# A change to a kernel

A Trainium2 kernel in raw Bass. Each change is traced through the code before it is run; then its result is given, and at the end why.

## The inputs

From the reference program:

~~~python
kernel_name = 'mk_adj_preln_d2_adj_r2_c246d4'
~~~

The reference program's inputs, by name, type and shape:

~~~text
x: float32 [32, 256, 512]
adj: float32 [256, 256]
L0_gnn_W_lang: float32 [512, 512]
L0_gnn_W_grav: float32 [512, 512]
L0_gnn_W_V: float32 [512, 512]
L0_gnn_W_O: float32 [512, 512]
L0_gnn_gate_logit: float32 []
L0_gnn_log_sigma: float32 []
L1_gnn_bias: float32 [512]
~~~

## The kernel

This version passes the check below. Parts that the changes do not touch are left out, as marked.

~~~python
from contextlib import ExitStack
import concourse.bass as bass
from concourse import mybir
F32 = mybir.dt.float32
F32R = mybir.dt.float32r
ALU = mybir.AluOpType
ACT = mybir.ActivationFunctionType
P = 128
LN_EPS = 1e-5
EPS = 1e-8
def adjacency_block(nc, x, adj, w_lang_t, w_grav_t, w_v, w_o_t, gate_logit, log_sigma, bias, out):
    B, N, D = x.shape
    DC = D // P
    NC = N // P
    GP = 2
    C = GP * NC
    PAIRS = B // GP
    assert (D, N) == (512, 256) and PAIRS % 2 == 0 and PAIRS >= 4 and DC == C == 4
    x_pairs = x.rearrange("(p g) (k r) d -> p r (g k) d", g=GP, r=P)
    out_pairs = out.rearrange("(p g) (k r) d -> p r (g k) d", g=GP, r=P)
    with ExitStack() as ctx:
        def sb(name, shape, dt=F32):
            return ctx.enter_context(nc.sbuf_tensor(name, shape, dt))
        def hi_lo(name, shape):
            return [sb(name + "_hi", shape, F32R), sb(name + "_lo", shape, F32R)]
        def sem(name):
            return ctx.enter_context(nc.semaphore(name))
        ring = [ctx.enter_context(nc.psum_tensor(f"ring{j}", [P, 512], F32)) for j in range(3)]
        rows = ctx.enter_context(nc.psum_tensor("rows", [P, GP, N], F32))
        gram = [[ctx.enter_context(nc.psum_tensor(f"gram{b}{k}", [P, 2, N], F32)) for k in range(NC)] for b in range(GP)]
        flat = lambda bank: bank[:].rearrange("p k n -> p (k n)")
        k_turned = [gram[b][0] for b in range(GP)]
        L, G = 0, 1
        PLACES = [(name, j) for name in ("yl_lo", "yg_lo", "x1_ready", "v_lo") for j in range(4)]
        TURNS_AND_OUTPUTS = [("hT_lo", 0), ("hT_lo", 1), ("out_ready", 0), ("hT_lo", 2), ("out_ready", 1), ("hT_lo", 3),
                             ("out_ready", 2), ("out_ready", 3)]
        H_TURNED = {0: (gram[0][0], 0), 1: (gram[0][1], 0), 3: (gram[1][0], 1)}
        PLACES += [place for place in TURNS_AND_OUTPUTS if place[0] != "hT_lo" or place[1] not in H_TURNED]
        Y_SPARE = {("yl_lo", 3): (gram[1][1], ("hT_lo", DC, 0, DC)), ("yg_lo", 1): (gram[0][1], ("hT_lo", DC, 0, 2)),
                   ("yg_lo", 3): (gram[1][1], ("yl_lo", DC, 0, DC))}
        PLACES = [place for place in PLACES if place not in Y_SPARE]
        assert len(PLACES) % 3 == 0
        def place_of(name, j):
            return PLACES.index((name, j))
# ... lines 45 to 57 left out
        x1 = sb("x1", [P, C, D])
# ... lines 59 to 72 left out
        def col(name, n=C, dt=F32):
            return sb("c_" + name, [P, n], dt)
# ... lines 75 to 86 left out
        names = """wait_carrier ld_x_0 ld_x_1 ld_x_2 ld_x_3 x_moved ld_adj ld_small ld_l_0 ld_l_1
            ld_g_0 ld_g_1 ld_bias ld_wv ld_wo st_out_0 st_out_1 st_out_2 st_out_3
            c_inexact mm_inexact c_ident c_ones c_mask c_adj2 c_exp c_col
            mm_wt_l mm_wt_g wn_l_hi wn_l_lo wn_g_hi wn_g_lo mm_a_l mm_a_g a_l_hi a_l_lo a_g_hi a_g_lo
            a_l_twice a_g_twice mm_low_l mm_low_g a_l_low a_g_low
            c_wv_hi c_wv_lo c_wo_hi c_wo_lo mm_wvo c_vo_hi c_vo_lo c_vo_half
            stat0 var0 rstd0 norm0 h_ready mm_t hT_hi hT_lo
            mm_yl yl_hi yl_lo mm_yg yg_hi yg_lo mm_v v_hi v_lo
            mm_q q_copied mm_s dg_l dg_g nrm_c rn_ready mm_bcl kl_mask kl_sum
            mm_bcg sqb y_lin y_dist kg_exp kg_sum
            col_l col_g kg_scaled k_ready mm_kt kT_hi kT_lo
            mm_o x1_ready stat1 var1 rstd1 norm1 h1_f h1_hi h1_lo x1_bias mm_l out_ready
            kl_scaled h1_f_pool x_biased out_staged late_out last_out""".split()
        S = {n: sem(n) for n in names}
        KIND = "lg"
        def after(eng, name, per, p, n):
            value = per * p + n
            if isinstance(value, int) and value <= 0:
                return
            eng.wait_ge(S[name], value)
        def standing_alone(eng):
            eng.sem_inc(S["wait_carrier"], 1)
        f = lambda t: t.bitcast(F32)
        def pairs(eng, one_pair, last_pair):
            one_pair(0, 0, first=True)
            later_pairs(eng, one_pair, last_pair)
        def later_pairs(eng, one_pair, last_pair):
            with eng.Fori(0, (PAIRS - 2) // 2) as turn:
                one_pair(2 * turn + 1, 1)
                one_pair(2 * turn + 2, 0)
            last_pair()
        def ring_bank(name, j):
            if name == "hT_lo" and j in H_TURNED:
                return flat(H_TURNED[j][0])
            if (name, j) in Y_SPARE:
                return flat(Y_SPARE[name, j][0])
            return ring[place_of(name, j) % 3][:]
        GRAMS = [flat(gram[b][k]) for b in range(GP) for k in range(NC)]
        turned_bank = [ring[0][:], ring[1][:], ring[2][:], flat(rows)]
        low_banks = [(ring[0][:], ring[1][:]), (ring[2][:], flat(rows))]
        def low_place(kind, j):
            if j == 3:
                return low_banks[kind][0][:, 0:3 * P]
            return low_banks[kind][1][:, (j - 1) * P:(2 * j - 1) * P]
        WARM = 7
        LAST = PAIRS - 1
        ATTEND_LAST = [(flat(gram[1][1]), ("y_lin", GP, LAST, 2)), (ring_bank("v_lo", 1), ("v_lo", C, LAST, 2)),
                       (flat(rows), ("kl_sum", C, LAST, NC)), (flat(gram[0][0]), ("kT_lo", GP, LAST, 1))]
        CONVOLVE_BEFORE = [(flat(gram[0][1]), ("kl_sum", C, LAST, C)), (ring_bank("v_lo", 2), ("v_lo", C, LAST, 3)),
# ... lines 136 to 138 left out
        x_last, out_last = x_in[LAST % 2], x_in[1 - LAST % 2]
        h_last, h1s_last = q_sb, [y[a][:, 0] for a in range(2)]
        def is_last(q):
            return isinstance(q, int) and q == LAST
        def x1_of(q):
            return x_last if is_last(q) else x1
        def h_of(q):
            return h_last if is_last(q) else h
        def affine_h1(eng, q, cs=range(C), half=0, done="h1_f"):
            after(eng, "norm1", 1, q, half + 1)
            standing_alone(eng)
            for c in cs:
                eng.tensor_scalar(h_of(q)[:, c, :], x1_of(q)[:, c, :], rs1[:, c:c + 1], nm1[:, c:c + 1],
                                  ALU.mult, ALU.add).then_inc(S[done], 1)
        block = ctx.enter_context(nc.Block())
        @block.sync
        def _(sp):
            def load(p, par, c):
                sp.dma_start(x_in[par][:, c, :], x_pairs[p][:, c, :]).then_inc(S[f"ld_x_{c}"], 16)
            by_rows = lambda w: w.rearrange("(c r) e -> r c e", r=P)
            for kind, w in ((L, w_lang_t), (G, w_grav_t)):
                for half in range(2):
                    e = slice(half * N, (half + 1) * N)
                    sp.dma_start(raw[kind][:, :, e], by_rows(w)[:, :, e]).then_inc(S[f"ld_{KIND[kind]}_{half}"], 16)
            for c in range(C):
                load(0, 0, c)
            sp.dma_start(adj_raw[:], by_rows(adj)).then_inc(S["ld_adj"], 16)
            sp.dma_start(raw_v[:], by_rows(w_v)).then_inc(S["ld_wv"], 16)
            sp.dma_start(raw_o[:], by_rows(w_o_t)).then_inc(S["ld_wo"], 16)
            sp.dma_start(bias_b[:], bias.unsqueeze(0).broadcast_to([P, D])).then_inc(S["ld_bias"], 16)
            sp.dma_start(scal[:, GATE:GATE + 1], gate_logit.to_broadcast([P, 1])).then_inc(S["ld_small"], 16)
            sp.dma_start(scal[:, LSIG:LSIG + 1], log_sigma.to_broadcast([P, 1])).then_inc(S["ld_small"], 16)
            sp.wait_ge(S["c_wv_lo"], DC)
            for c in range(C):
                load(1, 1, c)
            def store(q, c):
                after(sp, "out_ready", C, q + 1, c + 1)
                sp.dma_start(out_pairs[q][:, c, :], x1_of(q)[:, c, :]).then_inc(S[f"st_out_{c}"], 16)
            def one_pair(p, par, first=False):
                if not first:
                    for c in range(C):
                        after(sp, "x_moved", C, p - 1, c + 1)
                        load(p + 1, 1 - par, c)
                    for c in range(C):
                        store(p - 1, c)
            def last_pair():
                before = LAST - 1
                def store_last(made, n, q, c, src):
                    sp.wait_ge(S[made], n)
                    sp.dma_start(out_pairs[q][:, c, :], src[:, c, :]).then_inc(S[f"st_out_{c}"], 16)
                store(before, 0)
                store(before, 1)
                store_last("late_out", 1, before, 2, x1)
                store_last("last_out", 1, LAST, 0, out_last)
                store_last("late_out", 2, before, 3, x1)
                for c in (1, 2, 3):
                    store_last("last_out", c + 1, LAST, c, out_last)
            pairs(sp, one_pair, last_pair)
            for c in range(C):
                sp.wait_ge(S[f"st_out_{c}"], 16 + 16 * PAIRS)
        @block.tensor
        def _(pe):
            def product(dst, lhs, rhs, terms, then=None, passes=((0, 0), (0, 1), (1, 0))):
                for t in range(terms):
                    for a, b in passes:
                        mm = pe.matmul(dst, lhs(a, t), rhs(b, t), start=(t == 0 and (a, b) == passes[0]),
                                       stop=(t == terms - 1 and (a, b) == passes[-1]))
                if then is not None:
                    mm.then_inc(S[then], 1)
            def bank(reader, j, p, prior=None):
                place = place_of(reader, j)
                name, j = PLACES[(place - 3) % len(PLACES)]
                ahead = {"hT_lo": 1, "x1_ready": -1}.get(name, 0)
                if prior is not None:
                    after(pe, *prior)
                elif place >= 3 or not isinstance(p, int) or p > 0:
                    after(pe, name, 4, p + ahead - (place < 3), j + 1)
                return ring[place % 3][:]
            def turn_weights(kind, j):
                pe.wait_ge(S[f"ld_{KIND[kind]}_{j // 2}"], 16)
                if kind == G:
                    pe.wait_ge(S["wn_l_lo"], j + 1)
                for c in range(DC):
                    mm = pe.transpose(turned_bank[j][:, c * P:(c + 1) * P], raw[kind][:, c, j * P:(j + 1) * P], ident[:])
                mm.then_inc(S["mm_wt_" + KIND[kind]], 1)
# ... lines 224 to 234 left out
            def form_low(kind):
                pe.wait_ge(S[f"a_{KIND[kind]}_hi"], DC)
                pe.wait_ge(S["wn_g_lo"], 4 if kind == G else 2)
                for j in range(1, DC):
                    for i in range(j):
                        mm = pe.transpose(low_place(kind, j)[:, i * P:(i + 1) * P],
                                          f(a_form[kind][0][:, i, j * P:(j + 1) * P]), ident[:])
                    mm.then_inc(S["mm_low_" + KIND[kind]], 1)
            def turn_h_chunk(p, j):
                if j == 0:
                    after(pe, "h_ready", C, p + 1, C)
                if j in H_TURNED:
                    dst, b = flat(H_TURNED[j][0]), H_TURNED[j][1]
                    after(pe, "kl_mask", GP, p, b + 1)
                    after(pe, "y_lin", GP, p, b + 1)
                else:
                    dst = bank("hT_lo", j, p)
                for c in range(C):
                    mm = pe.transpose(dst[:, c * P:(c + 1) * P], h[:, c, j * P:(j + 1) * P], ident[:])
                mm.then_inc(S["mm_t"], 1)
            def project_y(p, kind, js=range(DC)):
                for j in js:
# ... lines 257 to 274 left out
                    mm.then_inc(S[f"mm_y{KIND[kind]}"], 1)
            def project_v(p, js, first):
                for j in js:
                    dst = bank("v_lo", j, p, ("c_vo_lo", 0, 0, DC) if first and j < 3 else None)
                    product(dst, lambda a, t: hT[a][:, t, j * P:(j + 1) * P], lambda b, t: w_vo[b][:, t, :], DC, "mm_v",
                            ((0, 0), (0, 1), (1, 2)))
            def gram_products(p, b, ks=range(NC)):
                after(pe, "yl_lo", DC, p, DC)
                after(pe, "yg_lo", DC, p, DC)
                after(pe, "hT_lo", DC, p, DC)
                after(pe, "kT_lo", GP, p - 1, b + 1)
                at = slice(b * N, (b + 1) * N)
                for k in ks:
                    c = NC * b + k
                    product(gram[b][k][:], lambda a, t: hT[a][:, t, c * P:(c + 1) * P], lambda a, t: y[a][:, :, t, at], DC, "mm_q")
            def mirror(p, b):
                after(pe, "q_copied", C, p, NC * (b + 1))
                for k in range(NC):
                    for kind in (G, L):
                        for j in range(NC):
                            at = kind * N + k * P
                            mm = pe.matmul(gram[b][k][:, kind, j * P:(j + 1) * P], q_sb[:, NC * b + j, at:at + P], ident[:],
                                           is_transpose=True, start=False, stop=True, skip_group_check=True)
                mm.then_inc(S["mm_s"], 1)
            def spread(column, done, dst=[rows[:, b, :] for b in range(GP)], bs=range(GP)):
                for b in bs:
                    for k in range(NC):
                        c = NC * b + k
                        mm = pe.transpose(dst[b][:, k * P:(k + 1) * P], column[:, c:c + 1].to_broadcast([P, P]), ident[:])
                mm.then_inc(S[done], 1)
            def spread_squares(p, first=False):
                if first:
                    pe.wait_ge(S["c_inexact"], 2)
                after(pe, "kl_sum", C, p - 1, C)
                after(pe, "dg_g", C, p, C)
                spread(sq, "mm_bcg")
            def spread_norms(p):
                after(pe, "sqb", 1, p, 1)
                after(pe, "rn_ready", 1, p, 1)
                spread(rn, "mm_bcl")
            def spread_squares_last(b):
                if b == 0:
                    after(pe, "kl_sum", C, LAST - 1, C)
                else:
                    after(pe, "kl_mask", GP, LAST, 1)
                    after(pe, "y_lin", GP, LAST, 1)
                after(pe, "dg_g", C, LAST, NC * (b + 1))
                spread(sq, "mm_bcg", last_sq, (b,))
            def spread_norms_last(b):
                after(pe, "sqb", 1, LAST, b + 1)
                after(pe, "rn_ready", 1, LAST, b + 1)
                spread(rn, "mm_bcl", last_rn, (b,))
            def turn_k_last(b):
                after(pe, "kg_scaled", C, LAST, NC * (b + 1))
                after(pe, "kl_scaled", C, 0, NC * (b + 1))
                for m in range(NC):
                    for k in range(NC):
                        dst = k_turned[b][:, m, k * P:(k + 1) * P]
                        pe.transpose(dst, kg[b][:, k, m * P:(m + 1) * P], ident[:])
                        mm = pe.matmul(dst, kl[b][:, k, m * P:(m + 1) * P], ident[:], is_transpose=True, start=False, stop=True,
                                       skip_group_check=True)
                mm.then_inc(S["mm_kt"], 1)
            def turn_k(q, bs=range(GP)):
                for b in bs:
                    after(pe, "k_ready", GP, q, b + 1)
                    after(pe, "hT_lo", DC, q + 1, 4 if b else 1)
                    for m in range(NC):
                        for k in range(NC):
                            mm = pe.transpose(k_turned[b][:, m, k * P:(k + 1) * P], kl[b][:, k, m * P:(m + 1) * P], ident[:])
                    mm.then_inc(S["mm_kt"], 1)
# ... lines 345 to 355 left out
            def convolve(p, j, passes):
                b, m = divmod(j, NC)
                if is_last(p):
                    dst, read = CONVOLVE_BEFORE[j]
                    after(pe, *read)
                else:
                    dst = bank("out_ready", j, p)
                after(pe, "h1_lo", C, p - 1, NC * (b + 1))
                product(dst, lambda a, t: adj2[a][:, t, m * P:(m + 1) * P], lambda a, t: h1s[a][:, NC * b + t, :], NC, "mm_l", passes)
# ... lines 365 to 375 left out
            def one_pair(p, par, first=False, passes=None):
                if first:
                    project_y(p, L, (0, 1))
                    pe.wait_ge(S["a_g_low"], DC - 1)
                    project_y(p, L, (2, 3))
                    pe.wait_ge(S["c_inexact"], 1)
                    pe.matmul(flat(rows), ones_r[:], inexact, start=True, stop=True).then_inc(S["mm_inexact"], 1)
                    pe.wait_ge(S["a_g_lo"], DC)
                    pe.wait_ge(S["a_g_twice"], DC - 1)
                    project_y(p, G)
                    pe.wait_ge(S["c_wv_lo"], DC)
                    pe.wait_ge(S["c_wo_lo"], DC)
                    for j in range(DC):
                        dst = bank("x1_ready", j, p, ("c_vo_lo", 0, 0, 1) if j == 3 else None)
                        product(dst, lambda a, t: wv_s[a][:, t, j * P:(j + 1) * P], lambda b, t: wo_s[b][:, t, :], DC, "mm_wvo")
                else:
                    project_y(p, L)
                    project_y(p, G, (0, 1, 2))
                    turn_k(p - 1)
                    project_y(p, G, (3,))
                    attend(p)
                gram_products(p, 0)
                gram_products(p, 1)
                mirror(p, 0)
                if first:
                    pe.wait_ge(S["c_vo_half"], DC)
                project_v(p, (0,), first)
                mirror(p, 1)
                project_v(p, (1,), first)
                spread_squares(p, first)
                project_v(p, (2,), first)
                spread_norms(p)
                project_v(p, (3,), first)
                for name, j in TURNS_AND_OUTPUTS:
                    if name == "hT_lo":
                        turn_h_chunk(p, j)
                    elif not first:
                        convolve(p, j, passes)
            def last_pair(passes):
                before = LAST
                project_y(LAST, L)
                project_y(LAST, G, (0, 1, 2))
                turn_k(LAST - 1)
                project_y(LAST, G, (3,))
                attend(before)
                gram_products(LAST, 0)
                gram_products(LAST, 1, (0,))
                mirror(LAST, 0)
                gram_products(LAST, 1, (1,))
                spread_squares_last(0)
                mirror(LAST, 1)
                project_v(LAST, (0,), False)
                spread_norms_last(0)
                spread_squares_last(1)
                project_v(LAST, (1,), False)
                spread_norms_last(1)
                project_v(LAST, (2,), False)
                turn_k_last(0)
                project_v(LAST, (3,), False)
                attend(PAIRS, (0,))
                turn_k_last(1)
                attend(PAIRS, (1, 2, 3))
                for j in range(C):
                    convolve(before, j, passes)
                for j in range(C):
                    convolve_last(j, passes)
# ... lines 442 to 471 left out
            def later(passes):
                later_pairs(pe, lambda p, par: one_pair(p, par, passes=passes), lambda: last_pair(passes))
# ... lines 474 to 480 left out
        def _(act):
            def round_hi(dst, src, done):
                act.activation(dst, src, ACT.Copy).then_inc(S[done], 1)
            def split_hi(p, made, place, dst, done, js=range(4)):
                for j in js:
                    after(act, made, 4, p, j + 1)
                    round_hi(dst[:, j, :], ring_bank(place, j), done)
            def split_y(p, kind, js):
                n = KIND[kind]
                split_hi(p, f"mm_y{n}", f"y{n}_lo", y[0][:, kind], f"y{n}_hi", js)
            def halve(p, made, bank, js=range(DC)):
                for j in js:
                    after(act, made, DC, p, j + 1)
                    act.activation(hT[0][:, j, :], bank(j), ACT.Copy, scale=0.5).then_inc(S["hT_hi"], 1)
            def normalise_h(p, par):
                after(act, "norm0", 1, p, 1)
                after(act, "mm_t", DC, p - 1, DC)
                if not (isinstance(p, int) and p < 2):
                    after(act, "h1_lo", C, p - 2, C)
                for c in range(C):
                    act.activation(h[:, c, :], x_in[par][:, c, :], ACT.Relu, bias=nm0[:, c:c + 1],
                                   scale=rs0[:, c:c + 1]).then_inc(S["h_ready"], 1)
            def normalise_h1(q, cs=range(C)):
                after(act, "norm1", 1, q, 1)
                for c in cs:
                    act.activation(h1s[0][:, c, :], x1[:, c, :], ACT.Relu, bias=nm1[:, c:c + 1],
                                   scale=rs1[:, c:c + 1]).then_inc(S["h1_hi"], 1)
            def normalise_h1_last(b):
                after(act, "norm1", 1, LAST, b + 1)
                for c in range(NC * b, NC * b + NC):
                    h1 = dict(bias=nm1[:, c:c + 1], scale=rs1[:, c:c + 1])
                    act.activation(h1s_last[0][:, c, :], x_last[:, c, :], ACT.Relu, **h1).then_inc(S["h1_hi"], 1)
                    if b == 0:
                        act.activation(h_last[:, c, :], x_last[:, c, :], ACT.Relu, **h1).then_inc(S["h1_f"], 1)
            def copy_q(p, cs):
                for c in cs:
                    after(act, "mm_q", C, p, c + 1)
                    act.activation(q_sb[:, c, :], GRAMS[c], ACT.Copy).then_inc(S["q_copied"], 1)
            def copy_sq_rows(p):
                after(act, "mm_bcg", 1, p, 1)
                act.activation(sq_b[:], rows[:], ACT.Copy).then_inc(S["sqb"], 1)
            def copy_sq_last(b):
                after(act, "mm_bcg", 1, LAST, b + 1)
                act.activation(sq_b[:, b, :], last_sq[b], ACT.Copy).then_inc(S["sqb"], 1)
            def scale_l_last(b):
                after(act, "col_l", 4, LAST, 4 * (b + 1))
                for k in range(NC):
                    c = NC * b + k
                    act.activation(kl[b][:, k, :], kl[b][:, k, :], ACT.Copy, scale=fac_l[:, c:c + 1]).then_inc(S["kl_scaled"], 1)
            def stage_before(c):
                after(act, "mm_l", C, LAST - 1, c + 1)
                act.activation(h[:, c, :], CONVOLVE_BEFORE[c][0], ACT.Copy).then_inc(S["out_staged"], 1)
            def clamp_distance(q, b):
                after(act, "y_lin", GP, q, b + 1)
                for k in range(NC):
                    c = NC * b + k
                    act.activation(kg[b][:, k, :], kg[b][:, k, :], ACT.Relu, bias=sq[:, c:c + 1]).then_inc(S["y_dist"], 1)
            def gauss(q, b):
                after(act, "y_dist", C, q, NC * (b + 1))
                act.activation(kg[b][:], kg[b][:], ACT.Exp, scale=scal[:, NEG_INV:NEG_INV + 1]).then_inc(S["kg_exp"], 1)
            def scale_g(q, b):
                after(act, "col_g", 3 * GP, q, 3 * (b + 1))
                for k in range(NC):
                    c = NC * b + k
                    act.activation(kg[b][:, k, :], kg[b][:, k, :], ACT.Copy, scale=fac_g[:, c:c + 1]).then_inc(S["kg_scaled"], 1)
            def kernel_hi(q, bs=range(GP)):
                for b in bs:
                    after(act, "mm_kt", GP, q, b + 1)
                    round_hi(kT[b][0][:], k_turned[b][:], "kT_hi")
            def turned_weights_hi(kind, js=range(DC)):
                for j in js:
                    act.wait_ge(S["mm_wt_" + KIND[kind]], j + 1)
                    round_hi(wn[kind][0][:, j, :], turned_bank[j], f"wn_{KIND[kind]}_hi")
            def raw_hi(dst, src, loaded, done, cs=range(DC)):
                act.wait_ge(S[loaded], 16)
                for c in cs:
                    round_hi(dst[0][:, c, :], src[:, c, :], done)
            def form_hi(kind, rows_of_a):
                for i in rows_of_a:
                    act.wait_ge(S["mm_a_" + KIND[kind]], i + 1)
                    round_hi(a_form[kind][0][:, i, i * P:D], GRAMS[i][:, i * P:D], f"a_{KIND[kind]}_hi")
            def form_low(kind):
                for j in range(1, DC):
                    act.wait_ge(S["mm_low_" + KIND[kind]], max(j, 2))
                    round_hi(a_form[kind][0][:, j, 0:j * P], low_place(kind, j), f"a_{KIND[kind]}_low")
# ... lines 566 to 588 left out
            def kernel_and_y(p):
                q = p - 1
                split_y(p, L, (0, 1))
                scale_g(q, 0)
                split_y(p, L, (2,))
                scale_g(q, 1)
                split_y(p, L, (3,))
                split_y(p, G, (0, 1, 2))
                kernel_hi(q)
                split_y(p, G, (3,))
            def one_pair(p, par, first=False):
                if first:
                    first_pair()
                else:
                    kernel_and_y(p)
                    copy_q(p, (0,))
                    normalise_h1(p - 1)
                    copy_q(p, (1, 2, 3))
                normalise_h(p + 1, 1 - par)
                split_hi(p, "mm_v", "v_lo", v[0], "v_hi", (0, 1))
                copy_sq_rows(p)
                clamp_distance(p, 0)
                clamp_distance(p, 1)
                split_hi(p, "mm_v", "v_lo", v[0], "v_hi", (2,))
                gauss(p, 0)
                gauss(p, 1)
                split_hi(p, "mm_v", "v_lo", v[0], "v_hi", (3,))
                halve(p + 1, "mm_t", lambda j: ring_bank("hT_lo", j))
            def last_pair():
                v_hi = lambda j: split_hi(LAST, "mm_v", "v_lo", v[0], "v_hi", (j,))
                kernel_and_y(LAST)
                copy_q(LAST, (0,))
                normalise_h1(LAST - 1, (0, 1))
                copy_q(LAST, (1,))
                normalise_h1(LAST - 1, (2, 3))
                copy_q(LAST, (2, 3))
                copy_sq_last(0)
                clamp_distance(LAST, 0)
                gauss(LAST, 0)
                v_hi(0)
                copy_sq_last(1)
                scale_g(LAST, 0)
                clamp_distance(LAST, 1)
                scale_l_last(0)
                gauss(LAST, 1)
                v_hi(1)
                v_hi(2)
                kernel_hi(LAST, (0,))
                scale_g(LAST, 1)
                scale_l_last(1)
                v_hi(3)
                kernel_hi(LAST, (1,))
                normalise_h1_last(0)
                stage_before(2)
                stage_before(3)
                normalise_h1_last(1)
            pairs(act, one_pair, last_pair)
        @block.vector
        def _(dve):
            def rest_lo(dst, src, hi, done):
                dve.tensor_tensor(dst, src, f(hi), ALU.subtract).then_inc(S[done], 1)
            def split_lo(p, made, place, dst, done, js=range(4)):
                for j in js:
                    after(dve, made, 4, p, j + 1)
                    rest_lo(dst[1][:, j, :], ring_bank(place, j), dst[0][:, j, :], done)
            def split_y(p, kind, js):
                n = KIND[kind]
                for j in js:
                    after(dve, f"y{n}_hi", DC, p, j + 1)
                    rest_lo(y[1][:, kind, j, :], ring_bank(f"y{n}_lo", j), y[0][:, kind, j, :], f"y{n}_lo")
            def twice_rest(p, bank, js=range(DC)):
                for j in js:
                    after(dve, "hT_hi", DC, p, j + 1)
                    dve.scalar_tensor_tensor(out=hT[1][:, j, :], in0=f(hT[0][:, j, :]), scalar=-2.0, in1=bank(j),
                                             op0=ALU.mult, op1=ALU.add).then_inc(S["hT_lo"], 1)
            def statistics(src, st, made, cs):
                for c in cs:
                    dve.bn_stats(st[:, c, :], src[:, c, :]).then_inc(S[made], 1)
            def load_statistics(p, par, cs):
                for c in cs:
                    after(dve, f"ld_x_{c}", 16, p, 16)
                    statistics(x_in[par], st0, "stat0", (c,))
            def mean_variance(p, st, mv, made, var, cs=range(C)):
                after(dve, made, C, p, cs[-1] + 1)
                standing_alone(dve)
                for c in cs:
                    dve.bn_aggr(mv[:, c, :], st[:, c, :]).then_inc(S[var], 1)
            def shift(p, mv, rs, nm, rstd, norm, cs=range(C), half=0):
                after(dve, rstd, 2, p, 2 * half + 2)
                at = slice(cs[0], cs[-1] + 1)
                dve.scalar_tensor_tensor(out=nm[:, at], in0=mv[:, at, 0], scalar=-1.0, in1=rs[:, at],
                                         op0=ALU.mult, op1=ALU.mult).then_inc(S[norm], 1)
            def diagonals(p, b):
                after(dve, "mm_s", GP, p, b + 1)
                for kind, dst, scale, done in ((G, sq, 0.5, "dg_g"), (L, nrm2, 1.0, "dg_l")):
                    for k in range(NC):
                        c = NC * b + k
                        dve.tensor_tensor_reduce(unused[:, kind, c, :], gram[b][k][:, kind, k * P:(k + 1) * P], ident[:], scale, 0.0,
                                                 ALU.mult, ALU.add, dst[:, c:c + 1]).then_inc(S[done], 1)
            def mask_cosine(p, b):
                for k in range(NC):
                    ins = dve.scalar_tensor_tensor(out=kl[b][:, k, :], in0=gram[b][k][:, L, :], scalar=0.0, in1=mask[:, k, :],
                                                   op0=ALU.max, op1=ALU.mult)
                ins.then_inc(S["kl_mask"], 1)
            def sum_cosine_last(b):
                after(dve, "mm_bcl", 1, LAST, b + 1)
                after(dve, "kl_mask", GP, LAST, b + 1)
                for k in range(NC):
                    c = NC * b + k
                    dve.tensor_tensor_reduce(kl[b][:, k, :], kl[b][:, k, :], last_rn[b], 1.0, 0.0,
                                             ALU.mult, ALU.add, sum_l[:, c:c + 1]).then_inc(S["kl_sum"], 1)
# ... lines 700 to 710 left out
            def sum_cosine(p):
                after(dve, "mm_bcl", 1, p, 1)
                for c in range(C):
                    b, k = divmod(c, NC)
                    after(dve, "kl_mask", GP, p, b + 1)
                    dve.tensor_tensor_reduce(kl[b][:, k, :], kl[b][:, k, :], rows[:, b, :], 1.0, 0.0,
                                             ALU.mult, ALU.add, sum_l[:, c:c + 1]).then_inc(S["kl_sum"], 1)
            def factor_l(p):
                n = 4
                after(dve, "kl_sum", C, p, C)
                dve.tensor_tensor(deg_l[:], rn[:], sum_l[:], ALU.mult).then_inc(S["col_l"], 1)
                after(dve, "col_l", n, p, 1)
                dve.tensor_scalar(degc_l[:], deg_l[:], EPS, None, ALU.max).then_inc(S["col_l"], 1)
                after(dve, "col_l", n, p, 2)
                dve.reciprocal(inv_l[:], degc_l[:]).then_inc(S["col_l"], 1)
                after(dve, "col_l", n, p, 3)
                dve.scalar_tensor_tensor(out=fac_l[:], in0=inv_l[:], scalar=scal[:, W_L:W_L + 1], in1=rn[:],
                                         op0=ALU.mult, op1=ALU.mult).then_inc(S["col_l"], 1)
            def distance(q, b):
                after(dve, "sqb", 1, q, b + 1 if is_last(q) else 1)
                for k in range(NC):
                    ins = dve.scalar_tensor_tensor(out=kg[b][:, k, :], in0=gram[b][k][:, G, :], scalar=-1.0, in1=sq_b[:, b, :],
                                                   op0=ALU.mult, op1=ALU.add)
                ins.then_inc(S["y_lin"], 1)
            def sum_gauss(q, b):
                after(dve, "kg_exp", GP, q, b + 1)
                cs = slice(NC * b, NC * b + NC)
                for k in range(NC):
                    c = NC * b + k
                    dve.tensor_tensor_reduce(kg[b][:, k, :], kg[b][:, k, :], mask[:, k, :], 1.0, 0.0,
                                             ALU.mult, ALU.add, sum_g[:, c:c + 1]).then_inc(S["kg_sum"], 1)
                n = 3 * GP
                after(dve, "kg_sum", C, q, NC * (b + 1))
                dve.tensor_scalar(degc_g[:, cs], sum_g[:, cs], EPS, None, ALU.max).then_inc(S["col_g"], 1)
                after(dve, "col_g", n, q, 3 * b + 1)
                dve.reciprocal(inv_g[:, cs], degc_g[:, cs]).then_inc(S["col_g"], 1)
                after(dve, "col_g", n, q, 3 * b + 2)
                dve.tensor_scalar(fac_g[:, cs], inv_g[:, cs], scal[:, W_G:W_G + 1], None, ALU.mult).then_inc(S["col_g"], 1)
            def mix(q, b):
                after(dve, "col_l", 4, q, 4)
                for k in range(NC):
                    c = NC * b + k
                    after(dve, "kg_scaled", C, q, c + 1)
                    ins = dve.scalar_tensor_tensor(out=kl[b][:, k, :], in0=kl[b][:, k, :], scalar=fac_l[:, c:c + 1],
                                                   in1=kg[b][:, k, :], op0=ALU.mult, op1=ALU.add)
                ins.then_inc(S["k_ready"], 1)
            def kernel_lo(q, bs=range(GP)):
                for b in bs:
                    after(dve, "kT_hi", GP, q, b + 1)
                    rest_lo(kT[b][1][:], k_turned[b][:], kT[b][0][:], "kT_lo")
            def residual(q, cs=range(C)):
                x1 = x1_of(q)
                for c in cs:
                    after(dve, "mm_o", C, q, c + 1)
                    if is_last(q):
                        dve.wait_ge(S["x_biased"], c + 1)
                    else:
                        after(dve, "x_moved", C, q, c + 1)
                    attended = ATTEND_LAST[c][0] if is_last(q) else ring_bank("x1_ready", c)
                    dve.tensor_tensor(x1[:, c, :], x1[:, c, :], attended, ALU.add).then_inc(S["x1_ready"], 1)
                    after(dve, "x1_ready", C, q, c + 1)
                    statistics(x1, st1, "stat1", (c,))
            def split_h1(q, cs=range(C)):
                split = h1s_last if is_last(q) else h1s
                for c in cs:
                    if is_last(q) and c == 3:
                        dve.wait_ge(S["h1_f_pool"], 1)
                    else:
                        after(dve, "h1_f", C, q, c + 1)
                    after(dve, "h1_hi", C, q, c + 1)
                    dve.scalar_tensor_tensor(out=split[1][:, c, :], in0=h_of(q)[:, c, :], scalar=0.0, in1=f(split[0][:, c, :]),
                                             op0=ALU.max, op1=ALU.subtract).then_inc(S["h1_lo"], 1)
            def finish(q, cs=range(C)):
                for c in cs:
                    after(dve, "x1_bias", C, q, c + 1)
                    after(dve, "mm_l", C, q, c + 1)
                    convolved = CONVOLVE_BEFORE[c][0] if isinstance(q, int) and q == LAST - 1 else ring_bank("out_ready", c)
                    dve.tensor_tensor(x1[:, c, :], x1[:, c, :], convolved, ALU.add).then_inc(S["out_ready"], 1)
            def finish_last(c):
                after(dve, "mm_l", C, LAST, c + 1)
                dve.tensor_tensor(out_last[:, c, :], out_last[:, c, :], ATTEND_LAST[c][0], ALU.add).then_inc(S["last_out"], 1)
            def square_adj():
                dve.wait_ge(S["ld_adj"], 16)
                squares = sq_b[:].rearrange("p b n -> p (b n)")
                dve.tensor_tensor(squares, adj_raw[:], adj_raw[:], ALU.mult).then_inc(S["c_adj2"], 1)
                dve.wait_ge(S["c_adj2"], 1)
                dve.tensor_copy(adj2[0][:], squares).then_inc(S["c_adj2"], 1)
                dve.wait_ge(S["c_adj2"], 2)
                rest_lo(adj2[1][:], squares, adj2[0][:], "c_adj2")
                dve.wait_ge(S["c_adj2"], 3)
                dve.tensor_scalar(inexact, f(adj2[1][:]).rearrange("p k n -> p (k n)"), 0.0, None, ALU.not_equal).then_inc(S["c_inexact"], 1)
# ... lines 802 to 815 left out
            def turned_weights_lo(kind, js=range(DC)):
                for j in js:
                    dve.wait_ge(S[f"wn_{KIND[kind]}_hi"], j + 1)
                    rest_lo(wn[kind][1][:, j, :], turned_bank[j], wn[kind][0][:, j, :], f"wn_{KIND[kind]}_lo")
            def raw_lo(dst, src, made, done, cs=range(DC)):
                for c in cs:
                    dve.wait_ge(S[made], c + 1)
                    rest_lo(dst[1][:, c, :], src[:, c, :], dst[0][:, c, :], done)
            def form_lo(kind, rows_of_a):
                for i in rows_of_a:
                    dve.wait_ge(S[f"a_{KIND[kind]}_hi"], i + 1)
                    rest_lo(a_form[kind][1][:, i, i * P:D], GRAMS[i][:, i * P:D], a_form[kind][0][:, i, i * P:D],
                            f"a_{KIND[kind]}_lo")
            def form_twice(kind):
                for i in range(DC - 1):
                    dve.wait_ge(S[f"a_{KIND[kind]}_lo"], i + 1)
                    right = a_form[kind][1][:, i, (i + 1) * P:D]
                    dve.tensor_scalar(right, f(right), 2.0, None, ALU.mult).then_inc(S[f"a_{KIND[kind]}_twice"], 1)
# ... lines 834 to 871 left out
                                  ALU.max).then_inc(S["c_inexact"], 1)
                dve.wait_ge(S["c_inexact"], 2)
                dve.tensor_copy(is_inexact[:], most_inexact[:]).then_inc(S["c_inexact"], 1)
                for j in range(DC):
                    dve.wait_ge(S["c_vo_half"], j + 1)
                    rest_lo(w_vo[1][:, j, :], ring_bank("x1_ready", j), w_vo[0][:, j, :], "c_vo_lo")
                load_statistics(1, 1, range(C))
                mean_variance(1, st0, mv0, "stat0", "var0")
                shift(1, mv0, rs0, nm0, "rstd0", "norm0")
                dve.wait_ge(S["c_mask"], 2)
            def kernel_and_y(p):
                q = p - 1
                split_y(p, L, (0,))
                sum_gauss(q, 0)
                split_y(p, L, (1,))
                sum_gauss(q, 1)
                split_y(p, L, (2, 3))
                mix(q, 0)
                mix(q, 1)
                split_y(p, G, (0, 1, 2))
                kernel_lo(q)
                split_y(p, G, (3,))
            def one_pair(p, par, first=False):
                q = p - 1
                if first:
                    first_pair()
                else:
                    kernel_and_y(p)
                    residual(q)
                    mean_variance(q, st1, mv1, "stat1", "var1")
                    load_statistics(p + 1, 1 - par, range(C))
                    shift(q, mv1, rs1, nm1, "rstd1", "norm1")
                    mean_variance(p + 1, st0, mv0, "stat0", "var0")
                    split_h1(q, (0, 1))
                    shift(p + 1, mv0, rs0, nm0, "rstd0", "norm0")
                    split_h1(q, (2, 3))
                diagonals(p, 0)
                mask_cosine(p, 0)
                split_lo(p, "v_hi", "v_lo", v, "v_lo", (0,))
                diagonals(p, 1)
                mask_cosine(p, 1)
                split_lo(p, "v_hi", "v_lo", v, "v_lo", (1,))
                distance(p, 0)
                distance(p, 1)
                split_lo(p, "v_hi", "v_lo", v, "v_lo", (2,))
                sum_cosine(p)
                factor_l(p)
                split_lo(p, "v_hi", "v_lo", v, "v_lo", (3,))
                for name, j in TURNS_AND_OUTPUTS:
                    if name == "hT_lo":
                        twice_rest(p + 1, lambda j: ring_bank("hT_lo", j), (j,))
                    elif not first:
                        finish(q, (j,))
            def last_pair():
                before = LAST - 1
                v_lo = lambda j: split_lo(LAST, "v_hi", "v_lo", v, "v_lo", (j,))
                kernel_and_y(LAST)
                residual(before)
                mean_variance(before, st1, mv1, "stat1", "var1")
                shift(before, mv1, rs1, nm1, "rstd1", "norm1")
                split_h1(before, (0, 1))
                diagonals(LAST, 0)
                mask_cosine(LAST, 0)
                split_h1(before, (2, 3))
                distance(LAST, 0)
                diagonals(LAST, 1)
                mask_cosine(LAST, 1)
                sum_cosine_last(0)
                sum_gauss(LAST, 0)
                distance(LAST, 1)
                factor_l_last(0)
                v_lo(0)
                sum_cosine_last(1)
                v_lo(1)
                sum_gauss(LAST, 1)
                kernel_lo(LAST, (0,))
                factor_l_last(1)
                v_lo(2)
                v_lo(3)
                residual(LAST, (0,))
                kernel_lo(LAST, (1,))
                residual(LAST, (1,))
                mean_variance(LAST, st1, mv1, "stat1", "var1", (0, 1))
                residual(LAST, (2,))
                shift(LAST, mv1, rs1, nm1, "rstd1", "norm1", (0, 1), 0)
                residual(LAST, (3,))
                mean_variance(LAST, st1, mv1, "stat1", "var1", (2, 3))
                finish(before, (0, 1))
                split_h1(LAST, (0, 1))
                shift(LAST, mv1, rs1, nm1, "rstd1", "norm1", (2, 3), 1)
                affine_h1(dve, LAST, (2,), 1)
                split_h1(LAST, (2, 3))
                for c in range(C):
                    finish_last(c)
            pairs(dve, one_pair, last_pair)
        @block.gpsimd
        def _(pool):
            def rstd(p, mv, ve, rs, var, done, cs=range(C), half=0):
                at = slice(cs[0], cs[-1] + 1)
                after(pool, var, C, p, cs[-1] + 1)
                standing_alone(pool)
                pool.tensor_scalar(ve[:, at], mv[:, at, 1], LN_EPS, None, ALU.add).then_inc(S[done], 1)
                after(pool, done, 2, p, 2 * half + 1)
                pool.tensor_tensor(rs[:, at], ve[:, at], neg_half[:, at], ALU.pow).then_inc(S[done], 1)
            def rstd_twice(p):
                after(pool, "var0", C, p, C)
                standing_alone(pool)
                pool.tensor_scalar(ve0[:], mv0[:, :, 1], LN_EPS, 0.25, ALU.add, ALU.mult).then_inc(S["rstd0"], 1)
                after(pool, "rstd0", 2, p, 1)
                pool.tensor_tensor(rs0[:], ve0[:], neg_half[:], ALU.pow).then_inc(S["rstd0"], 1)
            def add_bias(q, cs=range(C)):
                x1 = x1_of(q)
                for c in cs:
                    after(pool, "h1_lo", C, q, c + 1)
                    pool.tensor_tensor(x1[:, c, :], x1[:, c, :], bias_b[:], ALU.add).then_inc(S["x1_bias"], 1)
            def inverse_norms(p):
                after(pool, "dg_l", C, p, C)
                standing_alone(pool)
                pool.tensor_scalar(nrm2c[:], nrm2[:], 2.0 * EPS * EPS, None, ALU.max).then_inc(S["nrm_c"], 1)
                after(pool, "nrm_c", 1, p, 1)
                after(pool, "col_l", 4, p - 1, 4)
                pool.tensor_tensor(rn[:], nrm2c[:], neg_half[:], ALU.pow).then_inc(S["rn_ready"], 1)
            def move_x(q, par):
                for c in range(C):
                    after(pool, f"st_out_{c}", 16, q, 16)
                    if c == 0:
                        after(pool, "h_ready", C, q, C)
                    standing_alone(pool)
                    pool.tensor_copy(x1[:, c, :], x_in[par][:, c, :]).then_inc(S["x_moved"], 1)
            pool.memset(ident[:], 0.0).then_inc(S["c_ident"], 1)
            pool.wait_ge(S["c_ident"], 1)
# ... lines 1003 to 1010 left out
            pool.wait_ge(S["ld_bias"], 16)
            def one_pair(p, par, first=False):
                q = p - 1
                if not first:
                    move_x(q, 1 - par)
                    rstd(q, mv1, ve1, rs1, "var1", "rstd1")
                rstd_twice(p + 1)
                if not first:
                    affine_h1(pool, q)
                inverse_norms(p)
                if not first:
                    add_bias(q)
            def inverse_norms_last(b):
                at = slice(NC * b, NC * b + NC)
                after(pool, "dg_l", C, LAST, NC * (b + 1))
                standing_alone(pool)
                pool.tensor_scalar(nrm2c[:, at], nrm2[:, at], 2.0 * EPS * EPS, None, ALU.max).then_inc(S["nrm_c"], 1)
                after(pool, "nrm_c", 1, LAST, b + 1)
                after(pool, "col_l", 4, LAST - 1, 4)
                pool.tensor_tensor(rn[:, at], nrm2c[:, at], neg_half[:, at], ALU.pow).then_inc(S["rn_ready"], 1)
            def bias_x():
                after(pool, "x_moved", C, LAST - 1, C)
                standing_alone(pool)
                for c in range(C):
                    after(pool, "x1_ready", C, LAST - 1, c + 1)
                    pool.tensor_tensor(out_last[:, c, :], x_last[:, c, :], bias_b[:], ALU.add).then_inc(S["x_biased"], 1)
            def add_staged(c):
                pool.wait_ge(S["out_staged"], c - 1)
                after(pool, "h1_lo", C, LAST, C)
                after(pool, "x1_bias", C, LAST - 1, c + 1)
                pool.tensor_tensor(x1[:, c, :], x1[:, c, :], h[:, c, :], ALU.add).then_inc(S["late_out"], 1)
            def last_pair():
                before = LAST - 1
                move_x(before, 0)
                bias_x()
                rstd(before, mv1, ve1, rs1, "var1", "rstd1")
                affine_h1(pool, before)
                inverse_norms_last(0)
                add_bias(before, (0, 1))
                inverse_norms_last(1)
                after(pool, "col_l", 4, LAST, 4)
                add_bias(before, (2, 3))
                rstd(LAST, mv1, ve1, rs1, "var1", "rstd1", (0, 1), half=0)
                rstd(LAST, mv1, ve1, rs1, "var1", "rstd1", (2, 3), half=1)
                affine_h1(pool, LAST, (3,), 1, "h1_f_pool")
                add_staged(2)
                add_staged(3)
            pairs(pool, one_pair, last_pair)
def kernel(**inputs):
# ... lines 1060 to 1075 left out
    args = [nc.dram_tensor("in_" + name, a.shape, F32, kind="ExternalInput").ap() for name, a in arrays.items()]
    out = nc.dram_tensor("out", arrays["x"].shape, F32, kind="ExternalOutput").ap()
# ... lines 1078 to 1081 left out
~~~

## The check

Each version is built for the chip and then run in the instruction-level simulator with its race detector on. The run must end, and the outputs must be finite and agree with the reference within bounds. A version can fail by a data race, a semaphore race, a deadlock, NaN or inf, wrong values, a read of memory that it has not written, or a refusal by the build. The simulator fills memory that was never written with NaN and refuses most reads of bytes that still belong to an earlier tile. The race detector takes semaphore waits and drains, with what follows from them, as order. Queue order serves between TensorE's matmuls and transposes, except in the row-tile case below; on another engine it does not order a compute instruction's write after an earlier compute instruction's read, whatever the distance. It also counts as data races, when nothing orders them, two engines on one PSUM bank and 32-partition quadrant, reads included; two matmuls from different row tiles of one tiling mode into one bank and quadrant; and two Pool instructions in which different Q7 cores both read or both write the same 16 partitions, the cores being counted from each operand's start partition. A wait on an engine's compute instruction covers its earlier compute instructions. Most reads of SBUF or PSUM bytes last written under another tensor's name are refused, padding included.

## Change 1, to the kernel above

~~~diff
--- before.py
+++ after.py
@@ -96,7 +96,7 @@
             mm_bcg sqb y_lin y_dist kg_exp kg_sum
             col_l col_g kg_scaled k_ready mm_kt kT_hi kT_lo
             mm_o x1_ready stat1 var1 rstd1 norm1 h1_f h1_hi h1_lo x1_bias mm_l out_ready
-            kl_scaled h1_f_pool x_biased out_staged late_out last_out""".split()
+            kl_scaled h1_f_pool h1_f_dve x_biased out_staged late_out last_out""".split()
         S = {n: sem(n) for n in names}
         KIND = "lg"
         def after(eng, name, per, p, n):
@@ -183,16 +183,11 @@
                         store(p - 1, c)
             def last_pair():
                 before = LAST - 1
-                def store_last(made, n, q, c, src):
-                    sp.wait_ge(S[made], n)
-                    sp.dma_start(out_pairs[q][:, c, :], src[:, c, :]).then_inc(S[f"st_out_{c}"], 16)
                 store(before, 0)
+                for c in range(C):
+                    sp.wait_ge(S["last_out"], c + 1)
+                    sp.dma_start(out_pairs[LAST][:, c, :], out_last[:, c, :]).then_inc(S[f"st_out_{c}"], 16)
                 store(before, 1)
-                store_last("late_out", 1, before, 2, x1)
-                store_last("last_out", 1, LAST, 0, out_last)
-                store_last("late_out", 2, before, 3, x1)
-                for c in (1, 2, 3):
-                    store_last("last_out", c + 1, LAST, c, out_last)
             pairs(sp, one_pair, last_pair)
             for c in range(C):
                 sp.wait_ge(S[f"st_out_{c}"], 16 + 16 * PAIRS)
@@ -397,15 +392,14 @@
                 gram_products(p, 0)
                 gram_products(p, 1)
                 mirror(p, 0)
+                mirror(p, 1)
                 if first:
                     pe.wait_ge(S["c_vo_half"], DC)
                 project_v(p, (0,), first)
-                mirror(p, 1)
+                spread_squares(p, first)
                 project_v(p, (1,), first)
-                spread_squares(p, first)
-                project_v(p, (2,), first)
                 spread_norms(p)
-                project_v(p, (3,), first)
+                project_v(p, (2, 3), first)
                 for name, j in TURNS_AND_OUTPUTS:
                     if name == "hT_lo":
                         turn_h_chunk(p, j)
@@ -605,14 +599,14 @@
                     normalise_h1(p - 1)
                     copy_q(p, (1, 2, 3))
                 normalise_h(p + 1, 1 - par)
-                split_hi(p, "mm_v", "v_lo", v[0], "v_hi", (0, 1))
+                split_hi(p, "mm_v", "v_lo", v[0], "v_hi", (0,))
                 copy_sq_rows(p)
                 clamp_distance(p, 0)
                 clamp_distance(p, 1)
-                split_hi(p, "mm_v", "v_lo", v[0], "v_hi", (2,))
+                split_hi(p, "mm_v", "v_lo", v[0], "v_hi", (1,))
                 gauss(p, 0)
                 gauss(p, 1)
-                split_hi(p, "mm_v", "v_lo", v[0], "v_hi", (3,))
+                split_hi(p, "mm_v", "v_lo", v[0], "v_hi", (2, 3))
                 halve(p + 1, "mm_t", lambda j: ring_bank("hT_lo", j))
             def last_pair():
                 v_hi = lambda j: split_hi(LAST, "mm_v", "v_lo", v[0], "v_hi", (j,))
@@ -639,9 +633,12 @@
                 v_hi(3)
                 kernel_hi(LAST, (1,))
                 normalise_h1_last(0)
+                normalise_h1_last(1)
                 stage_before(2)
                 stage_before(3)
-                normalise_h1_last(1)
+                for c in (2, 3):
+                    act.wait_ge(S["late_out"], c - 1)
+                    act.dma_start(out_pairs[LAST - 1][:, c, :], x1[:, c, :]).then_inc(S[f"st_out_{c}"], 16)
             pairs(act, one_pair, last_pair)
         @block.vector
         def _(dve):
@@ -773,8 +770,8 @@
             def split_h1(q, cs=range(C)):
                 split = h1s_last if is_last(q) else h1s
                 for c in cs:
-                    if is_last(q) and c == 3:
-                        dve.wait_ge(S["h1_f_pool"], 1)
+                    if is_last(q) and c >= 2:
+                        dve.wait_ge(S["h1_f_dve" if c == 2 else "h1_f_pool"], 1)
                     else:
                         after(dve, "h1_f", C, q, c + 1)
                     after(dve, "h1_hi", C, q, c + 1)
@@ -881,15 +878,15 @@
                 dve.wait_ge(S["c_mask"], 2)
             def kernel_and_y(p):
                 q = p - 1
-                split_y(p, L, (0,))
-                sum_gauss(q, 0)
-                split_y(p, L, (1,))
+                split_y(p, L, (0, 1))
                 sum_gauss(q, 1)
                 split_y(p, L, (2, 3))
                 mix(q, 0)
                 mix(q, 1)
-                split_y(p, G, (0, 1, 2))
-                kernel_lo(q)
+                split_y(p, G, (0, 1))
+                kernel_lo(q, (0,))
+                split_y(p, G, (2,))
+                kernel_lo(q, (1,))
                 split_y(p, G, (3,))
             def one_pair(p, par, first=False):
                 q = p - 1
@@ -906,16 +903,17 @@
                     shift(p + 1, mv0, rs0, nm0, "rstd0", "norm0")
                     split_h1(q, (2, 3))
                 diagonals(p, 0)
+                diagonals(p, 1)
                 mask_cosine(p, 0)
+                mask_cosine(p, 1)
                 split_lo(p, "v_hi", "v_lo", v, "v_lo", (0,))
-                diagonals(p, 1)
-                mask_cosine(p, 1)
-                split_lo(p, "v_hi", "v_lo", v, "v_lo", (1,))
                 distance(p, 0)
                 distance(p, 1)
-                split_lo(p, "v_hi", "v_lo", v, "v_lo", (2,))
+                split_lo(p, "v_hi", "v_lo", v, "v_lo", (1,))
                 sum_cosine(p)
                 factor_l(p)
+                split_lo(p, "v_hi", "v_lo", v, "v_lo", (2,))
+                sum_gauss(p, 0)
                 split_lo(p, "v_hi", "v_lo", v, "v_lo", (3,))
                 for name, j in TURNS_AND_OUTPUTS:
                     if name == "hT_lo":
@@ -956,13 +954,14 @@
                 shift(LAST, mv1, rs1, nm1, "rstd1", "norm1", (0, 1), 0)
                 residual(LAST, (3,))
                 mean_variance(LAST, st1, mv1, "stat1", "var1", (2, 3))
-                finish(before, (0, 1))
-                split_h1(LAST, (0, 1))
+                split_h1(LAST, (0,))
+                finish(before, (0,))
                 shift(LAST, mv1, rs1, nm1, "rstd1", "norm1", (2, 3), 1)
-                affine_h1(dve, LAST, (2,), 1)
-                split_h1(LAST, (2, 3))
+                affine_h1(dve, LAST, (2,), 1, "h1_f_dve")
+                split_h1(LAST, (1, 2, 3))
                 for c in range(C):
                     finish_last(c)
+                finish(before, (1,))
             pairs(dve, one_pair, last_pair)
         @block.gpsimd
         def _(pool):
~~~

### Trace

**Step 1. The diff, in order.**
- names: adds semaphore `h1_f_dve`.
- SP `last_pair`: store (before,0), then the four `out_last` stores on `last_out` 1..4, then (before,1). Chunks 2 and 3 of before leave this queue.
- PE `one_pair`: `mirror(p, 1)` moves before V chunk 0, `spread_squares` before V chunk 1, `spread_norms` before V chunk 2. Touches gram banks, `rows`, ring banks.
- ACT `one_pair`: `v_hi` regrouped (0), (1), (2, 3).
- ACT `last_pair`: `normalise_h1_last(1)` before the stagings; two DMAs of `x1` added on `st_out_2` and `st_out_3`.
- DVE `split_h1`: chunk 2 of LAST waits `h1_f_dve`.
- DVE `kernel_and_y`: `sum_gauss(q, 0)` leaves; `kernel_lo` split around G chunk 2.
- DVE `one_pair`: both `diagonals`, both masks first; V rests regrouped; `sum_gauss(p, 0)` added.
- DVE `last_pair`: `finish` split, its chunk 1 last; `split_h1` reordered.

**Step 2. Does the new h1 semaphore count correctly?** Before LAST the pool gives `h1_f` 4*LAST increments. In LAST, ACT `normalise_h1_last(0)` adds two, and chunks 0 and 1 wait 4*LAST+1 and 4*LAST+2. The DVE affine now runs before `split_h1` chunk 1. Had it incremented `h1_f`, one ACT and one DVE increment could meet chunk 1's wait. It increments `h1_f_dve` instead, and chunk 2 waits for 1 there. Chunk 3 keeps `h1_f_pool`. Every wait has one source.

**Step 3. Tail, SP and DVE.** DVE runs split 0, finish(before,0), shift half 1, affine 2, split 1, 2, 3, `finish_last` 0..3, finish(before,1). SP's `store(before, 1)` wants `out_ready` 4*LAST+2. The offset of four comes from code left out; the `bank` function uses the same offset, and the number of increments is unchanged. `last_out` comes before it on both DVE and SP, so the order agrees.

Is `CONVOLVE_BEFORE[1]`, which is `ring_bank("v_lo", 2)`, overwritten before the delayed read? V chunk places are 9, 10, 11, 12 of 18, hence rings 0, 1, 2, 0. Chunk 2 is ring 2. `ATTEND_LAST` names gram11, ring 1, rows and gram00, and `finish_last` reads those four, so the last products land there. `convolve_last` itself is left out. Nothing printed writes ring 2 after that convolve. `x1[:, 1]` has no other late writer either.

**Step 4. Tail, ACT.** Can `normalise_h1_last(1)` before `stage_before` form a cycle? It waits `norm1` LAST+2, from DVE shift half 1. That needs `rstd1` 2*LAST+4 from the pool, after `mean_variance` (2,3), and on DVE the earlier split 0 (ACT half 0, already issued) and finish(before,0), which needs `mm_l` 4*before+1. PE gives that after `h1_lo` of before and an earlier `kl_sum`. None needs `out_staged`. The pool issues both LAST `rstd` calls and its affine before `add_staged`, so its wait on `out_staged` holds up nothing here. No cycle.

The added DMAs wait `late_out` 1 and 2, each incremented by the pool's add into that `x1` chunk. That add waits `x1_bias`, so the data is final. An ACT-issued plain DMA is HWDGE and legal.

Two queues now increment `st_out_2`. The Trainium skill's DMA page warns that DMAs in flight on one semaphore make partial counts meaningless. The last intermediate wait is `move_x(before, 0)`, at 16*before+16. The LAST store follows `last_out`, which depends on `x_biased`, after `x_moved`; the ACT store follows `late_out`, later on the pool. Neither can feed that wait. The final wait is the full 16+16*PAIRS, met only when everything has landed.

**Step 5. PE order in a middle pair.** `mirror(p, 1)` waits `q_copied` 4p+4. ACT reaches those copies after `normalise_h1(p-1)`, which needs DVE's residual and shift and pool's rstd, all fed by `attend(p)`, earlier on PE. No V product is among them. `spread_squares` waits `dg_g` 4p+4, from both `diagonals`, which wait only `mm_s`. `spread_norms` waits `sqb` p+1: ACT copies after `v_hi` 0, whose `mm_v` is already issued. V chunk 3 goes to ring 0 and waits `v_lo` 4p+1; DVE does it after the masks. V chunk 2 waits place 8, `x1_ready` 3 of the previous pair. Ring reads by ACT and DVE alternate through `v_hi`, so no bank is shared without an order.

In `rows`, the norms overwrite the squares only after `sqb`, and the next squares wait `kl_sum` 4(p-1)+4. Both readers are covered.

For p=0 PE waits mirror's `q_copied` 4 and then `c_vo_half`. The ACT prologue is left out, but the products for both were issued before either wait.

**Step 6. DVE against ACT in the pair.** ACT: v0, squares, clamp 0, clamp 1, v1, gauss 0, gauss 1, v2, v3. DVE: v0, distance 0, 1, v1, sum_cosine, factor, v2, sum_gauss 0, v3. Clamp waits `y_lin`, given by distance; distance waits `sqb`, before clamp on ACT. DVE v2 waits for ACT to pass gauss 1, which waits only `y_dist`. `sum_cosine` waits `mm_bcl`; PE needs V chunk 1 before it, with `x1_ready` already given. No cycle.

Gram banks: the early `diagonals(p, 1)` follows `mm_s` 2p+2. H chunks into gram00, gram01 and gram10 wait `kl_mask` and `y_lin`, and both DVE reads precede those increments.

**Step 7. `sum_gauss(p, 0)` moved.** Pair 0 now does it in pair 0; pair LAST-1 does b=0 in its own body and b=1 in `kernel_and_y(LAST)`; LAST does both. Once each, b=0 first, so `kg_sum` is 4q+2 then 4q+4 and `col_g` is 6q+3 then 6q+6, as waited.

Does it overwrite `fac_g[:, 0:2]` while ACT `scale_g(p-1, 0)` reads? DVE `mix(p-1)` waited `kg_scaled` earlier. Old reads of `sum_g` and `degc_g` are covered by `col_g` waits; the read of `inv_g` by `col_g` through `kg_scaled`. `kg[0]` is written after `kg_exp` 2p+1, and mix's old read is covered through `k_ready`, `mm_kt`, `kT_hi`.

The first read of `scal[:, W_G]` is now in pair 0. Its writer, `scalars`, is left out. If the prologue writes it on DVE, the `kl_sum` wait covers it; on ACT, the `v_hi` wait; on the pool, `rn_ready` through `mm_bcl`. A writer placed after the prologue cannot be excluded, but `factor_l` already reads `W_L` here.

**Step 8. Split `kernel_lo`.** It waits `kT_hi` 2q+1 before `yg_lo` of chunk 2. ACT gives it after `yg_hi` 2 and `mm_kt`. PE's G chunk 2 is place 4, waiting `yl_lo` of place 1; `turn_k` waits `k_ready` and `hT_lo`. None needs `yg_lo` 2. Its later user, place 7 in `attend`, comes after on PE. The two G rests before it need only `yg_hi`. No cycle. `sq` is rewritten next pair only after `kg_exp` of both halves, still waited by the remaining `sum_gauss(q, 1)`.

**Step 9. Weighing.** No fault follows from a printed line. The riskiest new access is the early `sum_gauss(p, 0)`, writing `fac_g` and `kg[0]`; `after(dve, "kg_scaled", C, q, c + 1)` in mix and the `kg_exp` wait close it. Next is the shared `st_out_2`/`st_out_3`, closed by the full-total wait. What remains is the hidden `scalars` and `convolve_last`. The forecast is a pass.

Verdict before the run: it passes the check (chance of passing: 90 in 100).

### Result

The version passed the check. It also gave the right result on a Trainium2 chip.

## Why change 1 passed

A near version failed with a semaphore race:

~~~text
SemaphoreRace: DVE (I-4162) waits for semaphore $199 h1_f >= 62, which can be met by Activation (I-3287) (incremented it to 62) and also by DVE (I-4160) (incremented it to 63): on hardware the wait may pass after either.
~~~

From that version to this one:

~~~diff
--- before.py
+++ after.py
@@ -97,5 +97,5 @@
             col_l col_g kg_scaled k_ready mm_kt kT_hi kT_lo
             mm_o x1_ready stat1 var1 rstd1 norm1 h1_f h1_hi h1_lo x1_bias mm_l out_ready
-            kl_scaled h1_f_pool x_biased out_staged late_out last_out""".split()
+            kl_scaled h1_f_pool h1_f_dve x_biased out_staged late_out last_out""".split()
         S = {n: sem(n) for n in names}
         KIND = "lg"
@@ -771,6 +771,6 @@
                 split = h1s_last if is_last(q) else h1s
                 for c in cs:
-                    if is_last(q) and c == 3:
-                        dve.wait_ge(S["h1_f_pool"], 1)
+                    if is_last(q) and c >= 2:
+                        dve.wait_ge(S["h1_f_dve" if c == 2 else "h1_f_pool"], 1)
                     else:
                         after(dve, "h1_f", C, q, c + 1)
@@ -958,5 +958,5 @@
                 finish(before, (0,))
                 shift(LAST, mv1, rs1, nm1, "rstd1", "norm1", (2, 3), 1)
-                affine_h1(dve, LAST, (2,), 1)
+                affine_h1(dve, LAST, (2,), 1, "h1_f_dve")
                 split_h1(LAST, (1, 2, 3))
                 for c in range(C):
~~~

The break point is the wait for h1 chunk 1 in the last pair. `LAST` is 15, so `after(dve, "h1_f", C, q, c + 1)` waits for 62: 60 pool increments from earlier pairs plus two from ACT `normalise_h1_last(0)`. The change moves `affine_h1(dve, LAST, (2,), 1, ...)` ahead of `split_h1(LAST, (1, 2, 3))`.

In the near version that affine still incremented `h1_f`. The message names the pair: the DVE wait I-4162 for >= 62 can be met by Activation I-3287 or by DVE I-4160. If ACT's second increment were late, the DVE one could fill the count. DVE might then read `h_last[:, 1]` before ACT wrote it. The `h1_hi` wait does not cover this, since ACT increments `h1_hi` for a chunk before it issues the activation into `h_last`. That order on a chip is not run.

In this version the affine increments `h1_f_dve`, and `split_h1` chunk 2 waits for 1 on it, so only ACT can bring `h1_f` to 62. The kernel before the change shared the semaphore safely, because `split_h1(LAST, (0, 1))` stood before the DVE affine.

The rule, from the check and the message, is that a wait must not be satisfiable by an increment that it did not count, unless that increment is ordered after the wait or after the increments that the wait counted.

The trace in hindsight. The forecast was right. Step 2 decided it: it found that one ACT and one DVE increment could meet chunk 1's wait, which is the near version's message with 62 for 4*LAST+2. Steps 3, 5 and 7 leaned on left-out lines for the `out_ready` offset of four, `convolve_last`, the ACT prologue and `scalars`. The simulator pass settles those doubts for the checker, and the chip run gave the right result. Step 9 ranked `sum_gauss(p, 0)` as riskiest, though the near fault lay at step 2.

To carry over. When a producer that increments a shared counter is moved ahead of a wait on that counter, recount which engines can bring it to the waited value. If a second engine can, with an increment ordered neither after the wait nor after the increments that the wait counted, give its increments and their consumer a semaphore of their own.
